# A change to a kernel

A Trainium2 kernel in raw Bass. Each change is traced through the code before it is run; then its result is given, and at the end why.

## The inputs

From the reference program:

~~~python
kernel_name = 'mk_gnn_ffn_d1_gnn_r32_a14cb3'
~~~

The reference program's inputs, by name, type and shape:

~~~text
x: float32 [3125, 256]
src: int32 [50000]
dst: int32 [50000]
edge_attr_194: float32 [50000, 194]
L0_gnn_Wq1: float32 [256, 256]
L0_gnn_bq1: float32 [256]
L0_gnn_Wk1: float32 [256, 256]
L0_gnn_bk1: float32 [256]
L0_gnn_Wv1: float32 [256, 256]
L0_gnn_bv1: float32 [256]
L0_gnn_We1: float32 [194, 256]
L0_gnn_Ws1: float32 [256, 256]
L0_gnn_bs1: float32 [256]
L0_gnn_Wq2: float32 [256, 256]
L0_gnn_bq2: float32 [256]
L0_gnn_Wk2: float32 [256, 256]
L0_gnn_bk2: float32 [256]
L0_gnn_Wv2: float32 [256, 256]
L0_gnn_bv2: float32 [256]
L0_gnn_We2: float32 [194, 256]
L0_gnn_Ws2: float32 [256, 256]
L0_gnn_bs2: float32 [256]
L0_ffn_Wg: float32 [256, 8]
L0_ffn_bg: float32 [8]
L0_ffn_W1: float32 [8, 256, 512]
L0_ffn_b1: float32 [8, 512]
L0_ffn_W2: float32 [8, 512, 256]
L0_ffn_b2: float32 [8, 256]
~~~

## The kernel

This version passes the check below. Parts that the changes do not touch are left out, as marked.

~~~python
from contextlib import ExitStack
import numpy as np
import concourse.bass as bass
from concourse import mybir
from concourse.alu_op_type import AluOpType as ALU
P = 128
N, D, H, C = 3125, 256, 4, 64
NB = -(-N // P)
NP = NB * P
E_REAL, ED = 50000, 194
T = 392
EDGES = T * P
WIN = P // 2
NW = -(-N // WIN)
LAST_NODE = NW * WIN - 1
S = T + NW - 1
# ... lines 17 to 21 left out
HW = C + 1
ROW = H * HW + H
MAXAT = H * HW
KAT, VAT = 8, 8 + D
SLOT = VAT + D
NULL = S * WIN
# ... lines 28 to 38 stand in the diff
AX = mybir.AxisListType
F32 = mybir.dt.float32
BF16 = mybir.dt.bfloat16
I32 = mybir.dt.int32
U32 = mybir.dt.uint32
ds = bass.ds
class Chain:
    def __init__(self, eng, sem, passed=None):
        self.eng, self.sem, self.passed, self.base, self.n = eng, sem, passed, 0, 0
    def after(self, ins, alone=False):
        ins.then_inc(self.sem, 1)
        self.n += 1
        if alone:
            wait_alone(self.eng, self.sem, self.base + self.n, self.passed)
        else:
            self.eng.wait_ge(self.sem, self.base + self.n)
# ... lines 55 to 57 left out
def kernel_program(nc, a):
    with ExitStack() as ctx:
        dram = lambda name, shape: nc.dram_tensor(name, shape, F32, kind="Internal").ap()
        tables = {"kv": dram("kv_table", (NP, 2 * D)), "skip": dram("skip_table", (NP, D)),
                  "part": dram("partials", (NULL + 1 + T, ROW))}
        scratch = lambda name, shape, dt: nc.dram_tensor(name, shape, dt, kind="Internal").ap()
        tables.update(local=scratch("local_dst", (S, P), BF16), flags=scratch("new_flags", (S, 2 * P), BF16),
                      slots=scratch("slot_rows", (2, S), I32))
        tables.update(z=dram("z_table", (NP + P, D)))
        keep = lambda name, shape, dt=F32: ctx.enter_context(nc.sbuf_tensor(name, shape, dt))
# ... lines 68 to 72 left out
        s_last = [ctx.enter_context(nc.semaphore(f"lastRows{i}")) for i in range(2)]
        s_later = [ctx.enter_context(nc.semaphore(f"laterBlocks{i}")) for i in range(2)]
        edges = ctx.enter_context(ExitStack())
        flags = lambda name, shape, dt=F32: edges.enter_context(nc.sbuf_tensor(name, shape, dt))
        k.update(q=flags("q", [P, 2 * NB, D]), dst_col=flags("dst_col", [P, S]),
                 last_col=flags("last_col", [P, S]), src_col=flags("src_col", [P, S], U32),
                 flags=flags("flags", [4 * G, HALVES, 2, P], BF16), slots=flags("slots", [1, 2, S], I32),
                 at_n=flags("at_n", [P, WIN]), own_n=flags("own_n", [P, 1]),
                 dlb=flags("dlb", [P, T], I32), dlc=flags("dlc", [CR, CH], I32), node=flags("node", [P, NB]),
                 cum=flags("cum", [P, NB + 1]), down=flags("down", [P, P]), wrap=flags("wrap", [P, P]))
# ... lines 83 to 86 left out
        with ExitStack() as ahead:
            early = lambda name, shape: ahead.enter_context(nc.sbuf_tensor(name, shape, F32))
            k.update(skip=early("skip1", [P, NB, D]), w2nd=early("w2nd", [P, 2, 4 * D]),
                     bias2nd=early("bias2nd", [P, 4 * D]))
            chain_pass(nc, a, tables, k, 1, s_last[0], k["skip"], s_later[0],
                       ((k["w2nd"], a["w2"].rearrange("(c p) n -> p c n", p=P)),
                        (k["bias2nd"], a["bias2"][None, :].to_broadcast([P, 4 * D]))), places=True)
            node_blocks(nc, a, tables, k, "middle", loads, s_later=s_later[0])
        edge_pass(nc, a, tables, k, 2, loads, s_last[1])
        edges.close()
        k.update(x1=keep("x1", [P, NB, D]), scratch=keep("scratch", [P, NB, D]),
                 w1=keep("w1", [P, XN, 2, XH]), w2=keep("w2", [P, XN, HC, D]), b1=keep("b1", [P, XN, XH]),
                 b2=keep("b2", [P, XN, D]))
        s_wx = ctx.enter_context(nc.semaphore("expertWeights"))
        weights = expert_weights(a, k)
# ... lines 102 to 107 stand in the diff
def expert_weights(a, k):
    w = []
    for e in range(XN):
        w.append((k["w1"][:, e], a["w1x"][e].rearrange("(c p) h -> p c h", p=P)))
        w.append((k["w2"][:, e], a["w2x"][e].rearrange("(c p) d -> p c d", p=P)))
    for e in range(XN):
        w.append((k["b1"][:, e], a["b1"][e:e + 1].to_broadcast([P, XH])))
        w.append((k["b2"][:, e], a["b2"][e:e + 1].to_broadcast([P, D])))
# ... lines 116 to 122 left out
    def sem(name):
        mine.append(nc.alloc_semaphore(prefix + name))
        return mine[-1]
    return sem
class EdgeLoads:
    def __init__(self, nc, a, tables, k, layer):
        self.nc, self.a, self.tables, self.k, self.layer = nc, a, tables, k, layer
        self.ctx = ExitStack()
    def __enter__(self):
        nm = f"e{self.layer}_"
        sb = lambda name, shape, dt=F32: self.ctx.enter_context(self.nc.sbuf_tensor(nm + name, shape, dt))
        sem = semaphores(self.nc, self.ctx, nm + "load_")
# ... lines 135 to 140 left out
        self.s_ft = [[sem(f"features{i}_{p}") for p in range(PAIRS)] for i in range(2)]
# ... lines 142 to 169 left out
def setup_and_first(nc, a, tables, k, loads):
    with ExitStack() as ctx:
        sb = lambda name, shape, dt=F32: ctx.enter_context(nc.sbuf_tensor("su_" + name, shape, dt))
        sem = lambda name: ctx.enter_context(nc.semaphore("su_" + name))
        node_i, node = sb("node_i", [P, NB], I32), k["node"]
        ends, ended = sb("ends", [P, T]), sb("ended", [P, 2, T])
        tile, idx = sb("tile", [P, NB]), sb("idx", [P, 2], U32)
        inside, upto = sb("inside", [P, 2, P], I32), sb("upto", [P, 2, P])
        part = sb("part", [P, NB])
        down, wrap, cum = k["down"], k["wrap"], k["cum"]
# ... lines 180 to 196 left out
        s_last, s_pool, s_v, s_ended, s_idx, s_counted, s_cum, s_null, s_nulled, s_ppassed = (
            sem(n) for n in ("lastLoaded", "pool", "vec", "ended", "idx", "counted", "cum", "null", "nulled", "ppassed"))
        s_slot, s_slots, s_slotrows, s_cut, s_spill, s_back, s_turnA, s_copied, s_turnB, s_source = (
            sem(n) for n in ("slot", "slots", "slotRows", "cut", "spilled", "reloaded", "turnA", "copied", "turnB",
# ... lines 201 to 206 left out
        def load_last(sp):
            sp.dma_start(dfb[:], a["dst_first"][None, :].to_broadcast([P, T])).then_inc(s_last, 16)
            sp.dma_start(dlb[:], a["dst_last"][None, :].to_broadcast([P, T])).then_inc(s_last, 16)
            for buffer, name in ((dlc, "dst_last_cols"), (dfc, "dst_first_cols"), (dbc, "dst_before_cols")):
                sp.dma_start(buffer[:], a[name]).then_inc(s_last, 16)
        def spill(sp):
            sp.wait_ge(s_slots, 1)
            by_row = lambda table: table.rearrange("(r c) x -> r c x", c=SC)
            sp.dma_start(tables["slots"][0].rearrange("(r c) -> r c", c=SC), t_u[:]).then_inc(s_spill, 16)
            sp.dma_start(tables["slots"][1].rearrange("(r c) -> r c", c=SC), w_i[:]).then_inc(s_spill, 16)
# ... lines 217 to 220 left out
            sp.dma_start(tables["part"][NULL:NULL + 1], null[:]).then_inc(s_nulled, 16)
        def reload(sp):
            sp.wait_ge(s_spill, 64)
            sp.dma_start(k["slots"][:], tables["slots"][None]).then_inc(s_back, 16)
# ... lines 225 to 233 left out
        def pool_work(pool):
            c = Chain(pool, s_pool)
            iota = lambda out, pattern, base, ch: c.after(nc.gpsimd.iota(
                out, pattern=pattern, base=base, channel_multiplier=ch, allow_small_or_imprecise_dtypes=True))
# ... lines 238 to 244 left out
            c.after(nc.gpsimd.affine_select(out=k["ident"][:], in_=k["ident"][:], compare_op=ALU.not_equal,
                                            fill=1.0, base=0, pattern=[[-1, P]], channel_multiplier=1))
# ... lines 247 to 254 left out
            c.after(nc.gpsimd.affine_select(out=k["tri"][:], in_=k["ones"][:], compare_op=ALU.is_ge, fill=0.0,
                                            base=0, pattern=[[1, P]], channel_multiplier=-1))
            c.after(nc.gpsimd.memset(down[:], 0.0))
            c.after(nc.gpsimd.affine_select(out=down[:], in_=down[:], compare_op=ALU.not_equal, fill=1.0,
                                            base=1, pattern=[[-1, P]], channel_multiplier=1))
            c.after(nc.gpsimd.memset(wrap[:], 0.0))
            c.after(nc.gpsimd.affine_select(out=wrap[:], in_=wrap[:], compare_op=ALU.not_equal, fill=1.0,
                                            base=-(P - 1), pattern=[[-1, P]], channel_multiplier=1))
            assert c.n == 14
        def pool_step(pool, j, s, use):
# ... lines 265 to 269 left out
            nc.gpsimd.indirect_dma_start(inside[:, s], None, a["dst"].rearrange("(t e) -> t e", e=P),
                                         bass.IndirectOffsetOnAxis(idx[:, s:s + 1], 0)).then_inc(s_rows[s], 16)
        def slot_rows(v, c):
            v.wait_ge(s_last, 80)
            c.after(nc.vector.tensor_single_scalar(dfb[:], dfb[:], 6, ALU.arith_shift_right))
            v.wait_ge(s_pool, 5)
# ... lines 276 to 288 left out
            nc.vector.tensor_scalar(base_w[:], wfs[:], float(WIN), None, ALU.mult).then_inc(s_slots, 1)
# ... lines 290 to 306 left out
        def vector_start(v):
# ... lines 308 to 317 left out
            v.wait_ge(s_pool, 6)
            c.after(nc.vector.tensor_tensor(k["chain_rows"][:, 0], dlc[:], tile64[:], ALU.add))
            c.after(nc.vector.tensor_tensor(k["chain_rows"][:, 1], dfc[:], tile64[:], ALU.add))
# ... lines 321 to 323 left out
        def count_inside(v, j, s, use):
            v.wait_ge(s_rows[s], use * 16)
            nc.vector.tensor_scalar(upto[:, s], inside[:, s], node[:, at(j)], 0.0, ALU.is_le, ALU.add,
                                    accum_out=part[:, at(j)]).then_inc(s_counted, 1)
# ... lines 328 to 346 left out
        def vector_end(v, c):
# ... lines 348 to 351 left out
            c.after(nc.vector.scalar_tensor_tensor(out=cum[:, 1:NB + 1], in0=tile[:], scalar=float(P), in1=part[:],
                                                   op0=ALU.mult, op1=ALU.add))
        def tensor_start(te):
            te.wait_ge(s_pool, 8)
# ... lines 356 to 370 left out
            "vector_start": vector_start, "vector_step": vector_step, "vector_turned": vector_turned,
            "vector_end": vector_end, "tensor_start": tensor_start, "tensor_turns": tensor_turns})
def each(eng, step, n=NB, ring=2, peel=1):
    for j in range(peel * ring + 1):
        step(j, j % ring, j // ring + 1)
# ... lines 376 to 382 stand in the diff
def block_of(ap, j):
    if isinstance(j, int):
        return ap[:, j]
    return ap[:, ds(j, 1)].rearrange("p o d -> p (o d)")
def blocks(table):
# ... lines 388 to 390 left out
def node_blocks(nc, a, tables, k, kind, loads, beside=None, s_later=None):
    gather, norm = kind == "middle", kind == "first"
    with ExitStack() as ctx:
        sb = lambda name, shape, dt=F32: ctx.enter_context(nc.sbuf_tensor(kind + "_" + name, shape, dt))
        sem = lambda name: ctx.enter_context(nc.semaphore(kind + "_" + name))
# ... lines 396 to 398 left out
        s_w, s_vec, s_z, s_turn, s_zT, s_mm, s_out = (
            sem(n) for n in ("weights", "vec", "z", "turned", "zT", "products", "outs"))
        s_in = [sem(f"in{i}") for i in range(2)]
        s_passed, s_ppassed = sem("passed"), sem("ppassed")
        if gather:
            skip, part = k["skip"], sb("part", [P, 2, ROW])
            den, joined = sb("den", [P, H]), sb("joined", [P, D])
            s_part = [sem(f"part{i}") for i in range(2)]
# ... lines 407 to 426 left out
        block = ctx.enter_context(nc.Block())
        @block.sync
        def _(sp):
            if norm:
                beside["load_last"](sp)
                sp.dma_start(xin[:, 0:3], blocks(a["x"])[:, 0:3]).then_inc(s_in[0], 16)
                sp.dma_start(w[:], a["w1"].rearrange("(c p) n -> p c n", p=P)).then_inc(s_w, 16)
                sp.dma_start(bias[:], a["bias1"][None, :].to_broadcast([P, 4 * D])).then_inc(s_w, 16)
                sp.dma_start(xin[:, 3:NB], blocks(a["x"])[:, 3:NB]).then_inc(s_in[1], 16)
            else:
                sp.dma_start(x_in[:, 0:8], blocks(a["x"])[:, 0:8]).then_inc(s_in[0], 16)
                sp.dma_start(x_in[:, 8:NB], blocks(a["x"])[:, 8:NB]).then_inc(s_in[1], 16)
# ... lines 439 to 463 left out
        def _(pool):
            if beside:
                beside["pool_work"](pool)
            def part_rows(j, s):
                if j >= 2:
                    pool.wait_ge(s_vec, (j - 1) * FRONT)
                nc.gpsimd.indirect_dma_start(part[:, s], None, tables["part"],
                                             bass.IndirectOffsetOnAxis(k["rows"][:, j:j + 1], 0)
                                             ).then_inc(s_part[s], 16)
            def add_x(j, s):
                if j == 0:
                    pool.wait_ge(s_in[0], 16)
                    pool.wait_ge(s_in[1], 16)
                pool.wait_ge(s_out, j + 1)
                own = outs[:, s, 3 * D:4 * D]
                nc.gpsimd.tensor_tensor(own, own, block_of(x_in, j), ALU.add).then_inc(s_skip, 1)
            if beside:
                each(pool, lambda j, s, use: beside["pool_step"](pool, j, s, use), peel=2)
            if gather:
                for j in range(NB + 4):
                    if j < NB:
                        part_rows(j, j % 2)
                    if j >= 4:
                        add_x(j - 4, j % 2)
        @block.vector
        def _(v):
            c = Chain(v, s_vec, s_passed)
            def begin(j, s, use):
                c.base, c.n = j * FRONT, 0
                if norm:
                    if isinstance(j, int) and j == 0:
                        v.wait_ge(s_in[0], 16)
# ... lines 496 to 525 left out
            def blocks_on(j, s, use):
# ... lines 527 to 532 left out
                if norm and isinstance(j, int) and j == 1:
                    v.wait_ge(s_w, 32)
                    v.wait_ge(s_in[1], 16)
# ... lines 536 to 547 left out
        def _(act):
            def step(j, s, use):
                if norm:
                    act.wait_ge(s_var, j + 1)
                    nc.scalar.activation(std[:], rs[:], ACT.Sqrt).then_inc(s_std, 1)
                act.wait_ge(s_turn, j + 1)
                turned = ps_turn[:, s, 0:D].rearrange("p (c n) -> p c n", c=2)
                if later(j):
                    act.wait_ge(s_mm, j - 1)
                nc.scalar.activation(zT[:, s], turned, ACT.Relu if kind == "middle" else ACT.Copy
                                     ).then_inc(s_zT, 1)
                if later(j, 3):
                    keep_q(j - 3, 1 - s)
            def keep_q(j, s):
                wait_alone(act, s_out, j + 1, s_apassed)
                for half in range(2):
                    own = rows_half(half)
                    cp = nc.scalar.copy(queries_of(j, half, own), outs[own, s, Q0:Q0 + D])
                cp.then_inc(s_q, 1)
            each(act, step, peel=2)
            for j in range(NB - 3, NB):
                keep_q(j, j % 2)
        @block.tensor
        def _(te):
# ... lines 572 to 608 left out
def edge_pass(nc, a, tables, k, layer, loads, s_last):
    with ExitStack() as ctx:
        nm = f"e{layer}_"
        sb = lambda name, shape, dt=F32: ctx.enter_context(nc.sbuf_tensor(nm + name, shape, dt))
        sem = semaphores(nc, ctx, nm)
# ... lines 614 to 631 left out
        s_g = [[sem(f"gathered{i}_{p}") for p in range(PAIRS)] for i in range(2)]
        s_st = [sem(f"stored{i}") for i in range(2)]
        block = ctx.enter_context(nc.Block())
# ... lines 635 to 662 left out
        def _(sp):
            def store(u, par, p):
                sp.wait_ge(s_res, u * PAIRS + (p + 1))
                lo = u * (G * WIN) + 2 * p * WIN
                rows = tables["part"][lo:lo + P] if isinstance(u, int) else tables["part"][ds(lo, P)]
                sp.dma_start(rows, res[:, par, p]).then_inc(s_st[par], 16)
            def stage(u, par, half2, has_a, has_c):
                if has_c:
                    sp.wait_ge(s_ee, u * PAIRS)
                if has_a and not is_last(u):
                    load_next(u, par)
                if has_c and not early(u, 2):
                    for p in range(PAIRS - 2, PAIRS):
                        store(u - 2, par, p)
                if has_c:
                    for p in range(PAIRS - 2):
                        store(u - 1, 1 - par, p)
            def load_next(u, par):
                loads.index(sp, u + 1, 1 - par)
                loads.rows_of_nodes(sp, u + 1, 1 - par)
                for p in range(PAIRS):
                    loads.features(sp, u + 1, 1 - par, p)
            stages(sp, stage)
            for p in range(PAIRS - 2, PAIRS):
                store(HALVES - 1, 1, p)
            for i in range(2):
                sp.wait_ge(s_st[i], 16 * PAIRS * (HALVES // 2))
        @block.gpsimd
        def _(pool):
            def stage(u, par, half2, has_a, has_c):
                if not has_a:
                    return
                wait_alone(pool, s_index[par], half2 * 16 + 16, s_ppassed)
                for p in range(PAIRS):
                    if not early(u, 2):
                        wait_alone(pool, s_sum, u * PAIRS + (p + 1 - 2 * PAIRS), s_ppassed)
                    for i in range(2):
                        g = i * PAIRS + p
                        nc.gpsimd.indirect_dma_start(work[:, par, i, p, KAT:SLOT], None, tables["kv"],
                                                     bass.IndirectOffsetOnAxis(si[:, par, g:g + 1], 0),
                                                     bounds_check=NP - 1, oob_is_err=False
                                                     ).then_inc(s_g[par][p], 16)
            def last_rows(c):
                until = min(HALVES - 1, (CR * (c + 1) - 1 + NW - 1) // G)
                for i in range(2):
                    wait_alone(pool, s_st[i], 16 * PAIRS * len(range(i, until + 1, 2)), s_ppassed)
                nc.gpsimd.indirect_dma_start(
# ... lines 710 to 716 stand in the diff
            te.wait_ge(s_w, 16)
            def features(u, par, half2, p):
                pair = u * PAIRS + p
                te.wait_ge(s_ft[par][p], half2 * 32 + 32)
                if not isinstance(u, int) or pair >= 2:
                    te.wait_ge(s_ee, pair - 1)
# ... lines 723 to 787 left out
        def _(act):
# ... lines 789 to 813 left out
            def stage(u, par, half2, has_a, has_c):
# ... lines 815 to 817 left out
                for p in range(PAIRS):
                    if has_a:
                        odd_ahead(u, p)
                    if has_c:
                        if p == 0:
                            act.wait_ge(s_mcol, u)
                            nc.scalar.activation(all_slots(1 - par)[:, :, C:MAXAT:HW], diff[:].rearrange("p h t -> p t h"),
                                                 ACT.Exp, scale=INV).then_inc(s_w8, 1)
# ... lines 826 to 835 left out
        def _(v):
# ... lines 837 to 843 left out
            def product(u, par, p):
# ... lines 845 to 849 left out
                nc.vector.tensor_tensor(prod[:, pair_slot(par, p)], work[:, par, :, p, KAT:VAT],
                                        ps_q[:, :, 0:D], ALU.mult).then_inc(s_prod, 1)
# ... lines 852 to 868 left out
            def maxima(u, par):
# ... lines 870 to 874 left out
                last = group(k["last_col"], u - 1)
                nc.vector.tensor_tensor(all_slots(1 - par)[:, :, MAXAT:ROW], col.rearrange("p h t -> p t h"),
                                        last.unsqueeze(2).to_broadcast([P, G, H]), ALU.mult).then_inc(s_mcol, 1)
            def windows(u, par):
                if not early(u, 2):
                    v.wait_ge(s_sum, u * PAIRS - PAIRS)
                nc.vector.tensor_tensor(seg[:, par], k["at_n"][:, None, :].to_broadcast([P, G, WIN]),
                                        group(k["dst_col"], u).unsqueeze(2).to_broadcast([P, G, WIN]),
                                        ALU.is_equal).then_inc(s_seg, 1)
# ... lines 884 to 924 left out
def chain_pass(nc, a, tables, k, layer, s_in, rows, s_later, ahead=(), places=False):
    with ExitStack() as ctx:
        nm = f"c{layer}_"
        sb = lambda name, shape, dt=F32: ctx.enter_context(nc.sbuf_tensor(nm + name, shape, dt))
        sem = lambda name: ctx.enter_context(nc.semaphore(nm + name))
        ps = lambda name, shape: ctx.enter_context(nc.psum_tensor(nm + name, shape, F32))
        last, first = k["last"], sb("first", [CR, CH, ROW])
# ... lines 932 to 936 left out
        ps_t, ps_in, ps_o = ps("ps_t", [P, 512]), ps("ps_in", [P, 3, 512]), ps("ps_o", [P, CH, 512])
        ps_top = [bank[0:CR, lo:lo + CH * H].rearrange("p (c h) -> p c h", c=CH) for bank, lo in ((ps_t, T), (ps_o[:, 1], 0))]
        GROUPS = ((0, 0, P), (1, P, 2 * P), (2, 2 * P, MAXAT))
        s_first, s_t, s_run, s_top, s_r, s_arg, s_weight, s_weighed, s_in_turn, s_sofar, s_o, s_side, s_share, s_vec, s_out, s_st = (
            sem(n) for n in ("first", "turned", "run", "top", "topBack", "arg", "weight", "weighed", "turnedIn",
                             "sofar", "sums", "side", "share", "vec", "out", "st"))
        s_ahead = sem("ahead")
        if places:
            node, cum, dlb = k["node"], k["cum"], k["dlb"]
# ... lines 946 to 949 left out
        block = ctx.enter_context(nc.Block())
        @block.sync
        def _(sp):
            sp.wait_ge(s_first, 16 * CH)
            for buffer, source in ahead:
                sp.dma_start(buffer[:], source).then_inc(s_ahead, 16)
            sp.dma_start(rows[:, 0:SOON], blocks(tables["skip"])[:, 0:SOON]).then_inc(s_ahead, 16)
            sp.wait_ge(s_out, 2)
            sp.dma_start(rows[:, SOON:NB], blocks(tables["skip"])[:, SOON:NB]).then_inc(s_later, 16)
            sp.wait_ge(s_st, 32)
# ... lines 960 to 965 stand in the diff
                    bass.IndirectOffsetOnAxis(k["chain_rows"][:, 1, c:c + 1].bitcast(U32), 0)).then_inc(s_first, 16)
        @block.tensor
        def _(te):
            if places:
                nc.tensor.matmul(before, k["down"][:], cum[:, 1:NB + 1], start=True, stop=False)
                nc.tensor.matmul(before, k["wrap"][:], cum[:, 0:NB], start=False, stop=True
                                 ).then_inc(s_prev, 1)
            te.wait_ge(s_in, 16 * CH)
            for c in range(CH):
                tr = nc.tensor.transpose(ps_t[0:H, c * CR:(c + 1) * CR], last[:, c, MAXAT:ROW],
# ... lines 976 to 978 left out
            for i in range(2):
                for c in range(CH):
# ... lines 981 to 983 left out
            for c in range(CH):
                te.wait_ge(s_weighed, c + 1)
                for g, lo, hi in GROUPS:
                    tr = nc.tensor.transpose(ps_in[0:hi - lo, g, c * CR:(c + 1) * CR], last[:, c, lo:hi],
# ... lines 988 to 1028 left out
        def _(v):
# ... lines 1030 to 1041 left out
            nc.vector.tensor_tensor(arg[:], last[:, :, MAXAT:ROW], ps_top[0], ALU.subtract).then_inc(s_arg, 1)
# ... lines 1043 to 1047 left out
            for q in range(CH):
                rows = by_head(last[:, q:q + 1, 0:MAXAT])
                nc.vector.tensor_tensor(rows, rows, of_head(weight[:, q:q + 1], 1), ALU.mult).then_inc(s_weighed, 1)
            v.wait_ge(s_r, 2)
            v.wait_ge(s_first, 16 * CH)
# ... lines 1053 to 1058 left out
            for g, lo, hi in GROUPS:
                v.wait_ge(s_in_turn, g + 1)
                nc.vector.tensor_tensor_scan(sofar[0:hi - lo, g, 1:T + 1], k["chain_same"][0:hi - lo],
                                             ps_in[0:hi - lo, g, 0:T], 0.0, ALU.mult, ALU.add).then_inc(s_sofar, 1)
# ... lines 1063 to 1072 left out
        def _(act):
            act.wait_ge(s_arg, 1)
            nc.scalar.activation(weight[:], arg[:], ACT.Exp, scale=INV).then_inc(s_weight, 1)
            act.wait_ge(s_side, 2)
            nc.scalar.activation(shares[:], sides[:], ACT.Exp, scale=INV).then_inc(s_share, 1)
            for q in range(0, CH, 2):
                act.wait_ge(s_out, q // 2 + 1)
                lo = NULL + 1 + q * CR
                nc.scalar.dma_start(tables["part"][lo:lo + 2 * CR].rearrange("(c r) w -> r c w", c=2), out[:, q:q + 2]
                                    ).then_inc(s_st, 16)
def last_blocks(nc, a, tables, k, s_later, weights, s_wx):
    RP, RZ = 6, 6
# ... lines 1085 to 1087 left out
    with ExitStack() as ctx:
        sb = lambda name, shape, dt=F32: ctx.enter_context(nc.sbuf_tensor("l_" + name, shape, dt))
        sem = lambda name: ctx.enter_context(nc.semaphore("l_" + name))
        x1, z = k["x1"], sb("z", [P, RZ, 2, D])
        part = sb("part", [P, RP, 2, ROW])
        den, joined = sb("den", [P, 2, H]), sb("joined", [P, 2, D])
        stats, mv, rs, nb = sb("stats", [P, 2, 6]), sb("mv", [P, NB, 2]), sb("rs", [P, NB]), sb("nb", [P, NB])
        zT, wg, bg, zero = sb("zT", [P, 2, 2, 2, P]), sb("wg", [P, 2, XN]), sb("bg", [P, XN]), sb("zero", [P, D])
        root = sb("root", [P, 1])
        ps_turn = ctx.enter_context(nc.psum_tensor("l_turn", [P, 2, 2, 2, P], F32))
        ps_sc = ctx.enter_context(nc.psum_tensor("l_scores", [P, 2, 512], F32))
        s_w, s_join, s_vec, s_x1, s_mv, s_var, s_std, s_nb, s_z, s_turn, s_zT, s_mm, s_score, s_zero, s_st = (
            sem(n) for n in ("weights", "joined", "vec", "x1", "mv", "var", "std", "nb", "z", "turned", "zT",
# ... lines 1101 to 1106 stand in the diff
        def pair_of(ap, p):
            return ap[:, 2 * p:2 * p + width(p)]
        def batch_of(b):
            return slice(2 * BATCH[b][0], min(2 * BATCH[b][1], NB))
        def batch_with(p):
            return [first <= p < end for first, end in BATCH].index(True)
        @block.sync
        def _(sp):
            sp.dma_start(wg[:], a["wg"].rearrange("(c p) n -> p c n", p=P)).then_inc(s_w, 16)
            sp.dma_start(bg[:], a["bg"][None, :].to_broadcast([P, XN])).then_inc(s_w, 16)
            sp.wait_ge(s_zero, 1)
            sp.dma_start(tables["z"][NP:NP + P], zero[:]).then_inc(s_st, 16)
            for p in range(NPAIR):
                rows = slice(2 * p * P, (2 * p + width(p)) * P)
                sp.wait_ge(s_x1, p + 1)
                if p == NPAIR - 1:
                    sp.dma_start(a["out"][rows.start:N], x1[0:N - rows.start, 2 * p]).then_inc(s_st, 16)
                else:
                    sp.dma_start(blocks(a["out"][rows]), pair_of(x1, p)).then_inc(s_st, 16)
                sp.wait_ge(s_z, p + 1)
                sp.dma_start(blocks(tables["z"][rows]), z[:, p % RZ, 0:width(p)]).then_inc(s_zst[p % RZ], 16)
                if p < len(weights):
                    sp.dma_start(*weights[p]).then_inc(s_wx, 16)
            sp.wait_ge(s_st, 16 * (1 + NPAIR))
            for r in range(RZ):
                sp.wait_ge(s_zst[r], 16 * len(range(r, NPAIR, RZ)))
        @block.gpsimd
        def _(pool):
            nc.gpsimd.memset(zero[:], 0.0).then_inc(s_zero, 1)
            for p in range(NPAIR):
                if p >= RP:
                    pool.wait_ge(s_join, p - RP + 1)
                for i in range(width(p)):
                    j = 2 * p + i
# ... lines 1141 to 1146 stand in the diff
            def join(p):
                w, ring = width(p), p % RP
                if 2 * p == SOON:
                    v.wait_ge(s_later, 16)
                v.wait_ge(s_part[ring], 16 * sum(width(o) for o in range(ring, p + 1, RP)))
                c.after(nc.vector.tensor_scalar(den[:, 0:w], part[:, ring, 0:w, C:MAXAT:HW], 1e-16, None, ALU.add))
                c.after(nc.vector.reciprocal(den[:, 0:w], den[:, 0:w]))
                sums = part[:, ring, 0:w, 0:MAXAT].rearrange("p b (h c) -> p b h c", h=H)[:, :, :, 0:C]
                nc.vector.tensor_tensor(joined[:, 0:w].rearrange("p b (h c) -> p b h c", h=H), sums,
                                        den[:, 0:w].unsqueeze(3).to_broadcast([P, w, H, C]), ALU.mult
# ... lines 1157 to 1171 left out
            def factors(b):
                v.wait_ge(s_std, b + 1)
                c.after(nc.vector.reciprocal(rs[:, batch_of(b)], rs[:, batch_of(b)]))
                nc.vector.scalar_tensor_tensor(out=nb[:, batch_of(b)], in0=mv[:, batch_of(b), 0], scalar=-1.0,
                                               in1=rs[:, batch_of(b)], op0=ALU.mult, op1=ALU.mult).then_inc(s_nb, 1)
            def score(p):
# ... lines 1178 to 1181 left out
                nc.vector.tensor_tensor(pair_of(k["scores"], p),
                                        ps_sc[:, s, 0:w * XN].rearrange("p (b n) -> p b n", n=XN),
                                        bg[:, None, :].to_broadcast([P, w, XN]), ALU.add).then_inc(s_score, 1)
# ... lines 1185 to 1201 left out
        def _(act):
# ... lines 1203 to 1205 left out
            def normed(p):
                ring = p % RZ
                act.wait_ge(s_nb, batch_with(p) + 1)
                if p >= RZ:
                    act.wait_ge(s_turn, p - RZ + 1)
                    act.wait_ge(s_zst[ring], 16 * (p // RZ))
# ... lines 1212 to 1238 left out
        def _(te):
            def turn(p):
                s, ring = p % 2, p % RZ
                te.wait_ge(s_z, p + 1)
                if p >= 2:
                    te.wait_ge(s_zT, p - 1)
                for i in range(width(p)):
                    for c in range(2):
                        tr = nc.tensor.transpose(ps_turn[:, s, i, c], z[:, ring, i, c * P:(c + 1) * P], k["ident"][:])
                tr.then_inc(s_turn, 1)
            def products(p):
                s = p % 2
                te.wait_ge(s_zT, p + 1)
                if p >= 2:
                    te.wait_ge(s_score, p - 1)
                for i in range(width(p)):
                    for c in range(2):
                        mm = nc.tensor.matmul(ps_sc[:, s, i * XN:(i + 1) * XN], zT[:, s, i, c], wg[:, c],
                                              start=(c == 0), stop=(c == 1))
                mm.then_inc(s_mm, 1)
            te.wait_ge(s_w, 32)
            turn(0)
            for p in range(NPAIR):
                if p + 1 < NPAIR:
                    turn(p + 1)
                products(p)
def route(nc, k, weights, s_wx):
    with ExitStack() as ctx:
        sb = lambda name, shape, dt=F32: ctx.enter_context(nc.sbuf_tensor("r_" + name, shape, dt))
        sem = lambda name: ctx.enter_context(nc.semaphore("r_" + name))
        ps_pre, ps_tot, ps_perm = (ctx.enter_context(nc.psum_tensor("r_ps" + n, [P, 512], F32))
                                   for n in ("pre", "tot", "perm"))
# ... lines 1271 to 1280 stand in the diff
        hot = k["x1"][:].bitcast(BF16).rearrange("p b (r n) -> p r b n", r=2)[:, :, :, 0:TX]
# ... lines 1282 to 1295 stand in the diff
            for buffer, source in weights:
# ... lines 1297 to 1320 stand in the diff
                c.after(tt(cand[:], score[:], over_b(best[:]), ALU.is_equal))
                c.after(nc.vector.scalar_tensor_tensor(
                    out=cand[:], in0=cand[:], scalar=-100.0, in1=at_e[:, None, :].to_broadcast([P, NB, XN]),
                    op0=ALU.mult, op1=ALU.add))
                c.after(nc.vector.tensor_reduce(low[:], cand[:], AX.X, ALU.min))
                c.after(tt(hit[:, r], cand[:], over_b(low[:]), ALU.is_equal))
                if r == 0:
# ... lines 1328 to 1334 stand in the diff
            flat = lambda t: t[:].rearrange("p e b -> p (e b)")
            c.after(nc.vector.tensor_copy(tot[:], from_ps(ps_tot)))
            c.after(nc.vector.tensor_tensor_scan(flat(upto), flat(keep), flat(tot), 0.0, ALU.mult, ALU.add))
            c.after(ts(tiles[:], upto[:, :, NB - 1], float(P - 1), None, ALU.add))
            c.after(nc.vector.tensor_copy(tiles_i[:], tiles[:]))
            c.after(nc.vector.tensor_single_scalar(tiles_i[:], tiles_i[:], 7, ALU.arith_shift_right))
            c.after(nc.vector.tensor_copy(tiles[:], tiles_i[:]))
            c.after(nc.vector.tensor_tensor_scan(ends[:], tiles[:], zero[:], 0.0, ALU.add, ALU.add))
            c.after(tt(begin[:], ends[:], tiles[:], ALU.subtract))
            c.after(ts(begin[:], begin[:], float(P), -1.0, ALU.mult, ALU.add))
            c.after(tt(place[:], upto[:], tot[:], ALU.subtract))
            c.after(tt(place[:], place[:], begin[:].unsqueeze(2).to_broadcast([P, XN, NB]), ALU.add))
            c.after(tt(place[:], place[:], from_ps(ps_pre), ALU.add))
            c.after(tt(place[:], place[:], by_e(goes[:]), ALU.mult))
            c.after(nc.vector.tensor_reduce(slots[:, 1], place[:].rearrange("p e b -> p b e"), AX.X, ALU.max))
# ... lines 1350 to 1369 stand in the diff
            c.after(nc.vector.tensor_copy(k["expert"][:], expert[:]))
            v.wait_ge(s_perm, 1)
            c.after(nc.vector.tensor_copy(perm[:], ps_perm[:, 0:TX]))
            c.after(tt(both[:], perm[:], ps_perm[:, TX:2 * TX], ALU.add))
            c.after(ts(none[:], both[:], 0.0, pad[:, 0:1], ALU.is_equal, ALU.mult))
            c.after(nc.vector.scalar_tensor_tensor(out=perm[:], in0=both[:], scalar=-1.0, in1=none[:],
                                                   op0=ALU.add, op1=ALU.add))
            c.after(nc.vector.tensor_copy(k["perm"][:], perm[:]))
        @block.tensor
        def _(te):
            te.wait_ge(s_goes, 1)
            goes_f = goes[:].rearrange("p b e -> p (b e)")
# ... lines 1382 to 1388 stand in the diff
            mm.then_inc(s_perm, 1)
def experts(nc, a, tables, k, s_wx):
    with ExitStack() as ctx:
        sb = lambda name, shape, dt=F32: ctx.enter_context(nc.sbuf_tensor("x_" + name, shape, dt))
        sem = lambda name: ctx.enter_context(nc.semaphore("x_" + name))
# ... lines 1394 to 1396 left out
        rows = sb("rows", [P, LONG], U32)
# ... lines 1398 to 1404 left out
        block = ctx.enter_context(nc.Block())
        def has_second_next(j):
            return not isinstance(j, int) or j + 2 < TX
# ... lines 1408 to 1413 left out
        def _(pool):
# ... lines 1415 to 1444 left out
        def _(te):
# ... lines 1446 to 1490 left out
            te.wait_ge(s_wx, 16 * 4 * XN)
# ... lines 1492 to 1496 left out
        def _(act):
            def copy_z(j, s):
                act.wait_ge(s_tz, j + 1)
                if later(j):
                    act.wait_ge(s_h, j - 1)
                nc.scalar.copy(zT[:, s], ps_z[:, s, 0:D].rearrange("p (c n) -> p c n", c=2)).then_inc(s_zT, 1)
            def step(j, s, use):
                act.wait_ge(s_th, j + 1)
                if later(j):
                    act.wait_ge(s_mm, j - 1)
                nc.scalar.activation(hid[:, s], ps_t[:, s, 0:XH], ACT.Gelu).then_inc(s_hid, 1)
                if has_second_next(j):
                    copy_z(j + 2, s)
            copy_z(0, 0)
            copy_z(1, 1)
            each(act, step, TX)
        @block.vector
        def _(v):
            def results(j, slot):
                e = expert_of(v, j)
                v.wait_ge(s_mm, j + 1)
                if later(j, RING):
                    v.wait_ge(s_add, j * 16 - 16 * (RING - 1))
                nc.vector.tensor_tensor(y[:, slot], ps_y[:, slot % 2, 0:D],
                                        k["b2"][:, ds(e, 1)].rearrange("p o d -> p (o d)"), ALU.add).then_inc(s_y, 1)
            def step(j, slot, use):
                s = slot % 2
                e = expert_of(v, j)
                v.wait_ge(s_h, j + 1)
                if later(j):
                    v.wait_ge(s_th, j - 1)
                nc.vector.tensor_tensor(pre[:, s], ps_h[:, s, 0:XH], k["b1"][:, ds(e, 1)].rearrange("p o h -> p (o h)"),
                                        ALU.add).then_inc(s_pre, 1)
                if has_previous(j):
                    results(j - 1, (slot - 1) % RING)
            v.wait_ge(s_wx, 16 * 4 * XN)
            each(v, step, TX, RING)
            results(TX - 1, (TX - 1) % RING)
        @block.sync
        def _(sp):
            sp.wait_ge(s_add, 16 * TX)
# ... lines 1538 to 1571 left out
~~~

## The check

Each version is built for the chip and then run in the instruction-level simulator with its race detector on. The run must end, and the outputs must be finite and agree with the reference within bounds. A version can fail by a data race, a semaphore race, a deadlock, NaN or inf, wrong values, a read of memory that it has not written, or a refusal by the build. The simulator fills memory that was never written with NaN and refuses most reads of bytes that still belong to an earlier tile. The race detector takes semaphore waits and drains, with what follows from them, as order. Queue order serves between TensorE's matmuls and transposes, except in the row-tile case below; on another engine it does not order a compute instruction's write after an earlier compute instruction's read, whatever the distance. It also counts as data races, when nothing orders them, two engines on one PSUM bank and 32-partition quadrant, reads included; two matmuls from different row tiles of one tiling mode into one bank and quadrant; and two Pool instructions in which different Q7 cores both read or both write the same 16 partitions, the cores being counted from each operand's start partition. A wait on an engine's compute instruction covers its earlier compute instructions. Most reads of SBUF or PSUM bytes last written under another tensor's name are refused, padding included.

## Change 1, to the kernel above

~~~diff
--- before.py
+++ after.py
@@ -28,11 +28,12 @@
 CH, CR = 4, T // 4
 XN, XH = 8, 512
 HC = XH // P
-TX = (2 * NP + XN * (P - 1)) // P
+TX = (2 * N + XN * (P - 1)) // P
 HUGE = 3e38
 WEIGHTS_EARLY = 5
 SOON = 8
 LOW = -1e30
+BIG = 65536.0
 INV = 1.0 / 8.0
 EPS = 1e-5
 ACT = mybir.ActivationFunctionType
@@ -102,6 +103,12 @@
         chain_pass(nc, a, tables, k, 2, s_last[1], k["x1"], s_later[1])
         k.update(scores=keep("scores", [P, NB, XN]),
                  perm=keep("perm", [P, TX], U32), expert=keep("expert", [1, TX], I32))
+        route_keep = lambda name, shape, dt=F32: keep("r_" + name, shape, dt)
+        k.update(at_e=route_keep("at_e", [P, XN]), at_t=route_keep("at_t", [P, TX], BF16),
+                 at_p=route_keep("at_p", [P, P], BF16), node_lo=route_keep("node_lo", [P, 1]),
+                 node_hi=route_keep("node_hi", [P, NB], BF16), pad=route_keep("pad", [P, 1]),
+                 keep=route_keep("keep", [P, XN, NB]), zero8=route_keep("zero8", [P, XN]),
+                 real=route_keep("real", [P, 1]), beyond=route_keep("beyond", [P, 1]))
         last_blocks(nc, a, tables, k, s_later[1], weights[0:2 * WEIGHTS_EARLY], s_wx)
         route(nc, k, weights[2 * WEIGHTS_EARLY:], s_wx)
         experts(nc, a, tables, k, s_wx)
@@ -376,7 +383,7 @@
     with eng.Fori(peel, (n - 1) // ring - 1) as it:
         for i in range(ring):
             step(it * ring + (1 + i), (1 + i) % ring, it + ((1 + i) // ring + 1))
-    for j in range(n - ring, n):
+    for j in range(((n - 1) // ring - 1) * ring + 1, n):
         step(j, j % ring, j // ring + 1)
 def later(j, ring=2):
     return not isinstance(j, int) or j >= ring
@@ -710,7 +717,7 @@
                     k["last"][:, c], None, tables["part"][0:(until + 1) * G * WIN],
                     bass.IndirectOffsetOnAxis(k["chain_rows"][:, 0, c:c + 1].bitcast(U32), 0)).then_inc(s_last, 16)
             stages(pool, stage)
-            for c in range(CH):
+            for c in range(CH - 1):
                 last_rows(c)
         @block.tensor
         def _(te):
@@ -960,6 +967,9 @@
             sp.wait_ge(s_ahead, 16 * (1 + len(ahead)))
         @block.gpsimd
         def _(pool):
+            nc.gpsimd.indirect_dma_start(
+                last[:, CH - 1], None, tables["part"][0:NULL],
+                bass.IndirectOffsetOnAxis(k["chain_rows"][:, 0, CH - 1:CH].bitcast(U32), 0)).then_inc(s_in, 16)
             for c in range(CH):
                 nc.gpsimd.indirect_dma_start(
                     first[:, c], None, tables["part"][0:NULL],
@@ -1101,6 +1111,7 @@
                              "products", "score", "zero", "stored"))
         s_part = [sem(f"part{i}") for i in range(RP)]
         s_zst = [sem(f"zStored{i}") for i in range(RZ)]
+        s_masks = sem("masks")
         block = ctx.enter_context(nc.Block())
         def width(p):
             return 1 if p == NPAIR - 1 else 2
@@ -1141,6 +1152,25 @@
                     nc.gpsimd.indirect_dma_start(part[:, p % RP, i], None, tables["part"],
                                                  bass.IndirectOffsetOnAxis(k["rows"][:, j:j + 1], 0)
                                                  ).then_inc(s_part[p % RP], 16)
+            iota = lambda out, pattern, base, ch: nc.gpsimd.iota(
+                out, pattern=pattern, base=base, channel_multiplier=ch, allow_small_or_imprecise_dtypes=True)
+            iota(k["at_e"][:], [[1, XN]], 0, 0)
+            iota(k["at_t"][:], [[1, TX]], 0, 0)
+            iota(k["at_p"][:], [[1, P]], 0, 0)
+            iota(k["node_lo"][:], [[1, 1]], 1, 1)
+            iota(k["node_hi"][:], [[P, NB]], 0, 0)
+            iota(k["pad"][:], [[1, 1]], NP + 1, 1)
+            nc.gpsimd.memset(k["keep"][:, :, 1:NB], 1.0)
+            nc.gpsimd.memset(k["keep"][:, :, 0:1], 0.0)
+            nc.gpsimd.memset(k["zero8"][:], 0.0)
+            nc.gpsimd.memset(k["real"][:], 1.0).then_inc(s_masks, 1)
+            nc.gpsimd.memset(k["beyond"][:], BIG).then_inc(s_masks, 1)
+            pool.wait_ge(s_masks, 2)
+            inside = N - (NB - 1) * P
+            nc.gpsimd.affine_select(out=k["real"][:], in_=k["real"][:], compare_op=ALU.is_ge, fill=0.0,
+                                    base=inside - 1, pattern=[[0, 1]], channel_multiplier=-1)
+            nc.gpsimd.affine_select(out=k["beyond"][:], in_=k["beyond"][:], compare_op=ALU.is_ge, fill=0.0,
+                                    base=-inside, pattern=[[0, 1]], channel_multiplier=1)
         @block.vector
         def _(v):
             c = Chain(v, s_vec)
@@ -1271,10 +1301,11 @@
         best, cand, low = sb("best", [P, NB]), sb("cand", [P, NB, XN]), sb("low", [P, NB])
         hit, rest = sb("hit", [P, 2, NB, XN]), sb("rest", [P, NB, XN])
         goes = sb("goes", [P, NB, XN])
-        keep, tot = sb("keep", [P, XN, NB]), sb("tot", [P, XN, NB])
+        keep, tot = k["keep"], sb("tot", [P, XN, NB])
         upto, place = sb("upto", [P, XN, NB]), sb("place", [P, XN, NB])
         tiles_i = sb("tiles_i", [P, XN], I32)
-        tiles, ends, begin, zero = (sb(n, [P, XN]) for n in ("tiles", "ends", "begin", "zero"))
+        tiles, ends, begin = (sb(n, [P, XN]) for n in ("tiles", "ends", "begin"))
+        zero = k["zero8"]
         slots, slots_i = sb("slots", [P, 2, NB]), sb("slots_i", [P, 2, NB], I32)
         lo_i, hi_i = sb("lo_i", [P, 2, NB], I32), sb("hi_i", [P, 2, NB], I32)
         lo, hi = sb("lo", [P, 2, NB], BF16), sb("hi", [P, 2, NB], BF16)
@@ -1282,14 +1313,13 @@
         halves = k["scratch"][:].bitcast(BF16)
         hot_lo = halves[:, :, 0:2 * P].rearrange("p b (r n) -> p r b n", r=2)
         hot_hi = halves[:, :, 2 * P:2 * P + 4 * TX].rearrange("p b (r n) -> p r b n", r=2)
-        at_e, at_t, at_p = sb("at_e", [P, XN]), sb("at_t", [P, TX], BF16), sb("at_p", [P, P], BF16)
-        node_lo, node_hi, pad = sb("node_lo", [P, 1]), sb("node_hi", [P, NB], BF16), sb("pad", [P, 1])
+        at_e, at_t, at_p = k["at_e"], k["at_t"], k["at_p"]
+        node_lo, node_hi, pad = k["node_lo"], k["node_hi"], k["pad"]
         both = sb("both", [P, TX])
         after, expert = sb("after", [1, TX, XN - 1]), sb("expert", [1, TX])
         none, perm = sb("none", [P, TX]), sb("permf", [P, TX])
-        s_pool, s_v, s_goes, s_cum, s_hot, s_perm = (
-            sem(n) for n in ("pool", "vec", "goes", "cum", "hot", "perm"))
-        BIG = 65536.0
+        s_v, s_goes, s_cum, s_beyond, s_found, s_hot, s_low, s_high, s_perm = (
+            sem(n) for n in ("vec", "goes", "cum", "beyond", "found", "hot", "low", "high", "perm"))
         block = ctx.enter_context(nc.Block())
         @block.sync
         def _(sp):
@@ -1297,24 +1327,22 @@
                 sp.dma_start(buffer, source).then_inc(s_wx, 16)
         @block.gpsimd
         def _(pool):
-            iota = lambda out, pattern, base, ch: nc.gpsimd.iota(
-                out, pattern=pattern, base=base, channel_multiplier=ch,
-                allow_small_or_imprecise_dtypes=True).then_inc(s_pool, 1)
-            iota(at_e[:], [[1, XN]], 0, 0)
-            iota(at_t[:], [[1, TX]], 0, 0)
-            iota(at_p[:], [[1, P]], 0, 0)
-            iota(node_lo[:], [[1, 1]], 1, 1)
-            iota(node_hi[:], [[P, NB]], 0, 0)
-            iota(pad[:], [[1, 1]], NP + 1, 1)
-            nc.gpsimd.memset(keep[:, :, 1:NB], 1.0).then_inc(s_pool, 1)
-            nc.gpsimd.memset(keep[:, :, 0:1], 0.0).then_inc(s_pool, 1)
-            nc.gpsimd.memset(zero[:], 0.0).then_inc(s_pool, 1)
+            for r in range(2):
+                pool.wait_ge(s_found, r + 1)
+                nc.gpsimd.tensor_tensor(hot_hi[:, r, :, TX:2 * TX], hot[:, r],
+                                        node_hi[:].unsqueeze(2).to_broadcast([P, NB, TX]), ALU.mult
+                                        ).then_inc(s_high, 1)
+        @block.scalar
+        def _(act):
+            for r in range(2):
+                act.wait_ge(s_found, r + 1)
+                nc.scalar.activation(hot_hi[:, r, :, 0:TX], hot[:, r], ACT.Copy, scale=node_lo[:, 0:1]
+                                     ).then_inc(s_low, 1)
         @block.vector
         def _(v):
             c = Chain(v, s_v)
             tt, ts = nc.vector.tensor_tensor, nc.vector.tensor_scalar
             over_b = lambda ap: ap.unsqueeze(2).to_broadcast([P, NB, XN])
-            v.wait_ge(s_pool, 9)
             score = k["scores"]
             for r in range(2):
                 c.after(nc.vector.tensor_reduce(best[:], score[:], AX.X, ALU.max))
@@ -1328,7 +1356,10 @@
                     c.after(nc.vector.scalar_tensor_tensor(out=rest[:], in0=hit[:, 0], scalar=-HUGE, in1=score[:],
                                                            op0=ALU.mult, op1=ALU.add))
                     score = rest
-            tt(goes[:], hit[:, 0], hit[:, 1], ALU.add).then_inc(s_goes, 1)
+            c.after(tt(goes[:], hit[:, 0], hit[:, 1], ALU.add))
+            nc.vector.tensor_scalar(goes[:, NB - 1], goes[:, NB - 1], k["real"][:, 0:1], None, ALU.mult
+                                    ).then_inc(s_goes, 1)
+            v.wait_ge(s_goes, 1)
             v.wait_ge(s_cum, 2)
             by_e = lambda ap: ap.rearrange("p b e -> p e b")
             from_ps = lambda ps: by_e(ps[:, 0:NB * XN].rearrange("p (b e) -> p b e", e=XN))
@@ -1350,20 +1381,20 @@
             c.after(nc.vector.scalar_tensor_tensor(out=place[:], in0=by_e(goes[:]), scalar=-BIG, in1=place[:],
                                                    op0=ALU.mult, op1=ALU.add))
             c.after(nc.vector.tensor_reduce(slots[:, 0], place[:].rearrange("p e b -> p b e"), AX.X, ALU.min))
-            c.after(ts(slots[:, 0], slots[:, 0], BIG, None, ALU.add))
+            ts(slots[:, 0], slots[:, 0], BIG, None, ALU.add).then_inc(s_beyond, 1)
+            ts(slots[:, 1, NB - 1:NB], slots[:, 1, NB - 1:NB], k["beyond"][:, 0:1], None, ALU.add).then_inc(s_beyond, 1)
+            v.wait_ge(s_beyond, 2)
             c.after(nc.vector.tensor_copy(slots_i[:], slots[:]))
             c.after(nc.vector.tensor_single_scalar(lo_i[:], slots_i[:], P - 1, ALU.bitwise_and))
             c.after(nc.vector.tensor_single_scalar(hi_i[:], slots_i[:], 7, ALU.arith_shift_right))
             c.after(nc.vector.tensor_copy(lo[:], lo_i[:]))
             c.after(nc.vector.tensor_copy(hi[:], hi_i[:]))
             for r in range(2):
+                tt(hot[:, r], hi[:, r].unsqueeze(2).to_broadcast([P, NB, TX]),
+                   at_t[:, None, :].to_broadcast([P, NB, TX]), ALU.is_equal).then_inc(s_found, 1)
+            for r in range(2):
                 tt(hot_lo[:, r], lo[:, r].unsqueeze(2).to_broadcast([P, NB, P]),
                    at_p[:, None, :].to_broadcast([P, NB, P]), ALU.is_equal).then_inc(s_hot, 1)
-                c.after(tt(hot[:, r], hi[:, r].unsqueeze(2).to_broadcast([P, NB, TX]),
-                           at_t[:, None, :].to_broadcast([P, NB, TX]), ALU.is_equal))
-                ts(hot_hi[:, r, :, 0:TX], hot[:, r], node_lo[:, 0:1], None, ALU.mult).then_inc(s_hot, 1)
-                tt(hot_hi[:, r, :, TX:2 * TX], hot[:, r], node_hi[:].unsqueeze(2).to_broadcast([P, NB, TX]),
-                   ALU.mult).then_inc(s_hot, 1)
             c.after(tt(after[:], at_t[0:1].unsqueeze(2).to_broadcast([1, TX, XN - 1]),
                        ends[0:1, None, 0:XN - 1].to_broadcast([1, TX, XN - 1]), ALU.is_ge))
             c.after(nc.vector.tensor_reduce(expert[:], after[:], AX.X, ALU.add))
@@ -1382,7 +1413,9 @@
             nc.tensor.matmul(ps_pre[:, 0:NB * XN], k["tri"][:], goes_f, start=True, stop=True).then_inc(s_cum, 1)
             nc.tensor.matmul(ps_tot[:, 0:NB * XN], k["ones"][:], goes_f, start=True, stop=True).then_inc(s_cum, 1)
             for r in range(2):
-                te.wait_ge(s_hot, 3 * r + 3)
+                te.wait_ge(s_hot, r + 1)
+                te.wait_ge(s_low, r + 1)
+                te.wait_ge(s_high, r + 1)
                 for b in range(NB):
                     mm = nc.tensor.matmul(ps_perm[:, 0:2 * TX], hot_lo[:, r, b], hot_hi[:, r, b],
                                           start=(r == 0 and b == 0), stop=(r == 1 and b == NB - 1))
~~~

### Trace

**Step 1. Hunks in order.**
- `TX` takes `2 * N` for `2 * NP`. `BIG` becomes global.
- Ten SBUF tensors named `r_...` are kept before `last_blocks`.
- The `each` tail starts at `((n - 1) // ring - 1) * ring + 1`.
- `edge_pass` runs `last_rows` for `CH - 1` chunks. `chain_pass` Pool gathers `last[:, CH - 1]`, incrementing `s_in`.
- `last_blocks`: adds `s_masks`; Pool iotas, memsets and two `affine_select`s.
- `route` takes its masks from `k`. The Pool block forms the high half of `hot_hi`, and a new ScalarE block forms the low half. New semaphores are `s_beyond, s_found, s_low, s_high`; `s_pool` goes.
- `goes` is masked by `real`, and `slots[:, 1, NB-1]` is raised by `beyond`.
- TensorE waits on three semaphores per `r`.

**Step 2. TX.** NB = 25, NP = 3200. Old: (6400 + 1016) // 128 = 57. New: (6250 + 1016) // 128 = 56. Are 56 tiles enough? They are if at most 2·3125 placements are made. Each expert adds at most 127 padding rows, so the bound holds once the 75 padding nodes are out. Step 6 tests that.

**Step 3. `each` with n = 56.** For ring 2, the prologue is 0..2. `Fori(1, 26)` gives it = 1 (3, 4), a middle it = 13 (27, 28), and it = 25 (51, 52). The tail starts at 26·2 + 1 = 53, giving 53, 54, 55. The old tail would have begun at 54 and dropped 53. For ring 4: prologue 0..4, loop 5..48, tail 49..55. With n = 25, ring 2, peel 2: 0..4, 5..22, 23..24, as before. Is the symbolic `has_second_next` safe? The largest symbolic j is 52, and 54 < 56. In the tail `copy_z` stops after j = 53. `RING` is not printed, but the old tail was complete for n = 57 only if it divides 56, and the new formula covers every ring. `results(TX - 1, (TX - 1) % RING)` closes the last tile, and SyncE waits for `16 * TX`.

**Step 4. The moved gather.** Before, `last_rows(3)` waited for stores up to HALVES-1. What orders it now? In `edge_pass`, SyncE ends with `sp.wait_ge(s_st[i], 16 * PAIRS * (HALVES // 2))`. The last store has parity 1, so HALVES is even and both waits cover every store before the block ends. The source `[0:NULL]` is 440·64 = 28160 rows, the extent of all stored windows. Count on `s_in`: 3·16 from the edge pass plus 16 here is 64, and `te.wait_ge(s_in, 16 * CH)` asks for 64. Three DMAs alone reach only 48, so the wait cannot be met early. The vector's printed read of `last[:, :, MAXAT:ROW]` comes with `ps_top[0]`, whose transposes follow that wait; the vector wait lines themselves are left out. ScalarE's stores to `part` start at NULL + 1, outside the gathered range. `last` is bound in `chain_pass`, and the pool function reads that closure.

**Step 5. Masks on Pool in `last_blocks`.** Each iota and memset writes its own bytes from partition 0, so no two Q7 cores share partitions. The two `k["keep"]` memsets touch disjoint columns. `affine_select` rewrites `real` and `beyond` in place: is the first write finished? Both memsets increment `s_masks` and `pool.wait_ge(s_masks, 2)` stands between. The Trainium skill's GPSIMD page warns that consecutive Pool instructions are no barrier between cores; the wait provides one. The last selects carry no increment, and their readers sit in `route`'s block. Printed `score` likewise writes `k["scores"]`, which `route` reads first with no semaphore, while TensorE waits only for `p - 1`. For the masks, block ends have to order engines; for `k["scores"]`, lines 1185 to 1201, which are left out, may hold a wait. The removed `s_pool` wait of 9 loses its producers with it, so nothing waits on a missing increment. All ten tensors are read under the names that wrote them, and no `r_` name repeats.

**Step 6. Mask values.** inside = 3125 - 3072 = 53. `real`: 52 - p ≥ 0 keeps 1 for p ≤ 52, else 0. `beyond`: p - 53 ≥ 0 keeps 65536 for p ≥ 53, else 0. The two are complementary. A padding row has goes = 0 for every expert, so place·goes = 0. `slots[:, 1]` is then 0 + 65536, and `slots[:, 0]` is 0 + 65536. Shifted by 7 this gives 512, exact in bf16 and above every `at_t` (≤ 55), so `hot` is zero. `lo` is 0, and a one in `hot_lo` meets a zero factor. Without `beyond`, row 0 of tile 0 would gain extra nodes, and that is closed. The mask on `goes[:, NB - 1]` precedes both counting matmuls through `s_goes`.

**Step 7. Vector ordering around the masks.** `c.after(tt(goes...))` waits before the in-place multiply, and `v.wait_ge(s_goes, 1)` precedes later reads. The two slot additions write different columns, each after waited reductions. `v.wait_ge(s_beyond, 2)` needs both before `slots_i` is formed.

**Step 8. The three-engine `hot_hi`.** r = 0: Vector writes `hot[:, 0]`, s_found = 1. ScalarE and Pool each wait for 1 and read it. r = 1: s_found = 2, writing `hot[:, 1]`, disjoint in `x1` (256 bf16 apart). Can wait 1 be met by the wrong increment? Both come from Vector in order. Layout per block of 512 bf16: `hot_lo` 0..255; `hot_hi` r = 0 256..367, r = 1 368..479. ScalarE writes the first 56 of each and Pool the next 56, with no shared byte. TensorE waits for `s_hot`, `s_low` and `s_high` at r + 1, one increment each per r, so it never reads a half-written block. s_hot now totals 2 rather than 6, matching waits 1 and 2. There is no cycle: ScalarE and Pool depend only on `s_found`, which Vector sends before waiting on `s_perm`.

**Step 9. Operand legality and values.** Pool multiplies bf16 SBUF operands only, with no PSUM. The ScalarE Copy takes `scale=node_lo[:, 0:1]`, a `[128,1]` fp32 pointer; the Trainium skill's ScalarE page allows scale as a per-partition pointer operand. Would Copy be an exception? The skill's page on the ScalarE activation tables names separate Copy operand handling but no ban on a pointer scale. Values p + 1 ≤ 128 and 128·b ≤ 3072 are exact in bf16. Output width 2·56 = 112 fp32 fits one bank.

**Step 10. Result of perm.** A filled slot receives p + 1 and 128b, and minus 1 gives the node. Node 0 gives 1, so the empty test on `both` stays sound. An empty slot gives NP + 1 + p - 1 = NP + p, a zero row of the z table, up to 3327 < 3328. All 112 columns are written in both passes.

**Step 11. Space.** The kept tensors add about 1.3 KB per partition. `x1`, `scratch` and the experts' weights take 141,312 bytes and the printed `last_blocks` buffers about 34 KB, clear of roughly 208 KiB. `route` loses what was moved.

**Step 12. Weighing.** No fault is found on printed lines. The riskiest access is TensorE's read of `hot_hi`, written by two other engines, closed by `te.wait_ge(s_low, r + 1)` and `te.wait_ge(s_high, r + 1)`. Next is the moved gather, closed by SyncE's final `s_st` waits. Remaining doubt lies in left-out chain and expert lines and the builder's view of Copy with a pointer scale. The forecast is a pass.

Verdict before the run: it passes the check (chance of passing: 85 in 100).

### Result

The version passed the check. It also gave the right result on a Trainium2 chip.

## Why change 1 passed

A near version deadlocked:

~~~text
DeadlockException: Deadlock detected!
simulate(): machine quiescent with 5 timeline(s) still parked — deadlock:
  Core 0: PL waits for PE, PE waits for PL.
  The program has branches, so an instruction said to be still to come may never run.
  Core 0: PL is stuck at I-11527 (EventSemaphore, just before kernel.py:1453): x_turnedZ (Sem236) is 45 and must be >= 49. PE I-12045 (Matmult, kernel.py:1485) adds 1 on each pass of its loop, and PE is stuck in that loop at I-12207; 5 more instructions would add to it.
[cut]
~~~

From that version to this one:

~~~diff
--- before.py
+++ after.py
@@ -384,5 +384,5 @@
         for i in range(ring):
             step(it * ring + (1 + i), (1 + i) % ring, it + ((1 + i) // ring + 1))
-    for j in range(n - ring, n):
+    for j in range(((n - 1) // ring - 1) * ring + 1, n):
         step(j, j % ring, j // ring + 1)
 def later(j, ring=2):
~~~

The change sets `TX` to 56, and the place easiest to break is the tail of `each`. The loop covers whole rings only, and the old tail `range(n - ring, n)` meets its end only where `ring` divides n - 1.

- **Old n = 57:** 56 divides by 2 and by 4, so nothing was dropped at those ring sizes.
- **n = 56, ring 2:** the loop ends at 52. The old tail starts at 54, so 53 is lost.
- **n = 56, ring 4 (a ring size assumed, since `RING` is not printed):** the loop ends at 48. The old tail starts at 52, so 49 to 51 are lost.

The new start `((n - 1) // ring - 1) * ring + 1` gives 53 and 49, directly after each loop.

The near version differs only in that line. Its Pool is stuck with `x_turnedZ` at 45 and needing 49, while TensorE, which raises it, is stuck in its own loop. That fits Pool having skipped steps whose work TensorE awaits. Which steps is likely rather than shown, since the Pool and TensorE code of `experts` is left out.

The deciding rule comes from the code: every engine must run each step from 0 to n - 1 once, because the waits count them. The message confirms the hang.

Among the other new risks, some close on `v.wait_ge(s_beyond, 2)`, the `s_low` and `s_high` waits, and SyncE's final `s_st` waits.

The trace in hindsight. The forecast was right. Step 3 decided it: the trace ran ring sizes 2 and 4 by hand, found that the old tail would have dropped 53, and showed the new start meeting the loop's end. Its closing step nevertheless names the `hot_hi` read as riskiest and leaves the tail out.

Step 11 is false in "about 34 KB": the printed `last_blocks` buffers add up to 32,708 bytes. The space conclusion is unaffected.

Step 3 left `RING` open, and steps 4 and 5 rested partly on left-out wait lines and on block ends ordering engines. The pass settles for the simulator that those places are sound, and the chip gave the right result. The doubt about a ScalarE Copy with a pointer scale is settled too: it built and gave right values.

To carry over. When an alteration changes the trip count of a peeled, ring-unrolled loop, list the last loop index and the first tail index for each ring size in use; after a prologue of `peel * ring + 1` steps, as in `each`, a tail written as `n - ring` fits only counts where the ring divides n - 1.
